# A change to a kernel

A Trainium2 kernel in raw Bass. Each change is traced through the code before it is run; then its result is given, and at the end why.

## The inputs

The reference program's inputs, by name, type and shape:

~~~text
L0_attn_x: float32 [1, 1024, 256]
L0_attn_w_qkv: float32 [256, 768]
L0_attn_w_out: float32 [256, 256]
L0_attn_decay_param: float32 [16]
L0_ffn_router_w: float32 [8, 256]
L0_ffn_w_gate_up: float32 [8, 256, 1024]
L0_ffn_w_down: float32 [8, 512, 256]
L0_ffn_shared_gate_up: float32 [256, 1024]
L0_ffn_shared_down: float32 [512, 256]
~~~

## The kernel

This version passes the check below. Parts that the changes do not touch are left out, as marked.

~~~python
from contextlib import ExitStack
import concourse.bass as bass
from concourse import mybir
ALU = mybir.AluOpType
ACT = mybir.ActivationFunctionType
AX = mybir.AxisListType
F32 = mybir.dt.float32
F32R = mybir.dt.float32r
BF16 = mybir.dt.bfloat16
I32 = mybir.dt.int32
P = 128
HEADS = 16
EPS_LN = 1e-5
EPS_DEN = 1e-6
SLOTS = 144
HS = SLOTS // 2
WARM = 14
STRIP = 32
def build(nc, x, w_qkv, w_out, decay_param, router_w, w_gate_up, w_down, shared_gate_up, shared_down, out):
    _, T, D = x.shape
    E, _, F2 = w_gate_up.shape
    F = F2 // 2
    NT = T // P
    KC = D // P
    FC = F // P
    NH = T // 512
    TH = NT // NH
    HC = HEADS // KC
    HD = D // HEADS
    TILES = (T + E * (SLOTS - 1)) // SLOTS
    STEPS = (T - 1) // SLOTS
    ROWS = (TILES + 3) * SLOTS
    x_rows = x.rearrange("a (i p) d -> p (a i) d", p=P)
    out_rows = out.rearrange("a (i p) d -> p (a i) d", p=P)
    sorted_rows = nc.dram_tensor("sorted_rows", (ROWS, D), F32, kind="Internal").ap()
    rden_rows = nc.dram_tensor("rden_rows", (NT * D, P), F32, kind="Internal").ap()
    den_rows = nc.dram_tensor("den_rows", (NT * HEADS, P), F32, kind="Internal").ap()
    with ExitStack() as ctx:
        def sb(name, shape, dt):
            return ctx.enter_context(nc.sbuf_tensor(name, shape, dt))
        def sem(name):
            return ctx.enter_context(nc.semaphore(name))
        ident = sb("ident", [P, P], F32)
        before = sb("before", [P, P], BF16)
        ones = sb("ones", [P, P], BF16)
        nothing = sb("nothing", [P, P], BF16)
        eps = sb("eps", [P, 1], F32)
        root_eps = sb("root_eps", [P, 1], F32)
        head_of = sb("head_of", [P, STRIP], F32)
        spread = sb("spread", [HEADS, KC, P], F32)
        em = sb("em", [P, E], F32)
        em_int = sb("em_int", [P, E], I32)
        steps_int = sb("steps_int", [P, E, STEPS + 1], I32)
        steps = sb("steps", [P, E, STEPS + 1], F32)
        restart = sb("restart", [P, E, NT], F32)
        ones8 = sb("ones8", [P, E], F32)
        ZK = 16
        ZW = ROWS * D // P // ZK
        zeros = sb("zeros", [P, ZW], F32)
        x_sb = sb("x_sb", [P, NT, D], F32)
# ... lines 61 to 84 left out
        base = sb("base", [P, E], F32)
# ... lines 86 to 99 left out
        decay = sb("decay", [P, KC], F32)
        ez = sb("ez", [P, 2, 512], F32)
        rz = sb("rz", [P, 2, 512], F32)
        q_sb = sb("q_sb", [P, KC, T], F32)
        ksum = sb("ksum", [P, KC, T], F32)
        kvsum = sb("kvsum", [P, KC, T], F32)
        den = sb("den", [NT * HEADS, P], F32)
        rden = sb("rden", [NT * HEADS, P], F32)
        att_hi = sb("att_hi", [P, KC, T], F32R)
        att_lo = sb("att_lo", [P, KC, T], F32R)
        sgu = sb("sgu", [P, KC, F2], F32)
        sgu_hi = sb("sgu_hi", [P, KC, F2], F32R)
        sgu_lo = sb("sgu_lo", [P, KC, F2], F32R)
        sdn = sb("sdn", [P, FC, D], F32)
# ... lines 114 to 126 left out
        sdn_hi = second_hi[:, 0:FC * D].rearrange("p (f d) -> p f d", f=FC)
        sdn_lo = second_lo[:, 0:FC * D].rearrange("p (f d) -> p f d", f=FC)
        wout_hi = second_hi[:, FC * D:(FC + KC) * D].rearrange("p (c d) -> p c d", c=KC)
        wout_lo = second_lo[:, FC * D:(FC + KC) * D].rearrange("p (c d) -> p c d", c=KC)
        h_sb = sgu[:, 0, :].rearrange("p (b t) -> p b t", b=2)
        den_h = sgu[:, 1, 0:512]
        act_sb = rz
        silu_early = early[:, 2 * D:].rearrange("p (b t) -> p b t", b=2)
        def silu_of(k):
            return (act_sb if k == LAST else silu_early)[:, k % 2, :]
        rspread = ksum
        y_tok = q_sb[:, :, :].rearrange("p c (j d) -> p (c j) d", d=D)
        ps = ctx.enter_context(nc.psum_tensor("ps", [P, 8, 512], F32))
        ROUTE = 6
        logit_ps = ps[:, 7, 0:NT * 2 * E].rearrange("p (i h e) -> p e i h", h=2, e=E)
        rank_ps = ps[:, ROUTE, 128:128 + NT * E]
        count_ps = ps[:, ROUTE, 192:192 + NT * E]
# ... lines 144 to 157 left out
        s_const = sem("s_const")
# ... lines 159 to 196 left out
        s_q = sem("s_q")
        s_qkv_sum = sem("s_qkv_sum")
        s_qk = sem("s_qk")
        s_den = sem("s_den")
        s_rden = sem("s_rden")
        s_denc = sem("s_denc")
        s_denst = sem("s_denst")
        s_denld = sem("s_denld")
        s_rdram = sem("s_rdram")
        s_spread = sem("s_spread")
        s_att = sem("s_att")
        s_atth = sem("s_atth")
        s_attl = sem("s_attl")
        s_shi = sem("s_shi")
        s_slo = sem("s_slo")
# ... lines 212 to 221 left out
        s_xgc = sem("s_xgc")
        s_gup = sem("s_gup")
        s_silu = sem("s_silu")
        s_hr = sem("s_hr")
# ... lines 226 to 231 left out
        s_gather = [sem(f"s_gather{i}") for i in range(NT)]
        s_acc = sem("s_acc")
        s_sum = sem("s_sum")
        s_fin = sem("s_fin")
        s_out = sem("s_out")
        s_dve = sem("s_dve")
        block = ctx.enter_context(nc.Block())
        gu_dram = w_gate_up.rearrange("e (c p) n -> e p c n", p=P)
        dn_dram = w_down.rearrange("e (c p) n -> e p c n", p=P)
        LAST = NH * FC - 1
        gate_bank = [4, 0, 2, 4, 0, 2, 4, 2]
        DEN = 6
        bank_user = {3: 0, 4: 1, 5: 2, 6: 3}
        def three(o, w_hi, w_lo, m_hi, m_lo, start, stop):
            nc.tensor.matmul(o, w_hi, m_hi, start=start, stop=False)
            nc.tensor.matmul(o, w_hi, m_lo, start=False, stop=False)
            return nc.tensor.matmul(o, w_lo, m_hi, start=False, stop=stop)
        @block.sync
        def _(sp):
            def x_load(n):
                two = slice(2 * n, 2 * n + 2)
                sp.dma_start(x_sb[:, two, :], x_rows[:, two, :]).then_inc(s_x[n - TH // 2], 16)
            def w_load(j, s_w):
                cols = slice(j * D, (j + 1) * D)
                sp.dma_start(wqkv[:, :, cols], w_qkv.rearrange("(c p) n -> p c n", p=P)[:, :, cols]).then_inc(s_w, 16)
            for i in range(0, TH, 2):
                sp.dma_start(x_sb[:, i, :], x_rows[:, i, :]).then_inc(s_xt[i], 16)
            w_load(1, s_wk)
            sp.wait_ge(s_xt[TH - 2], 16)
            sp.wait_ge(s_xt[TH - 1], 16)
            w_load(2, s_wv)
            x_load(2)
# ... lines 264 to 266 left out
            sp.dma_start(sgu[:, :, :], shared_gate_up.rearrange("(c p) n -> p c n", p=P)).then_inc(s_sgu, 16)
            sp.wait_ge(s_const, 1)
            sp.dma_start(sorted_rows.rearrange("r d -> (r d)").rearrange("(p k w) -> p k w", p=P, k=ZK),
                         zeros[:, :].unsqueeze(1).broadcast_to([P, ZK, ZW])).then_inc(s_zero, 16)
            sp.dma_start(sdn[:, :, :], shared_down.rearrange("(c p) n -> p c n", p=P)).then_inc(s_sdn, 16)
            sp.dma_start(wout[:, :, :], w_out.rearrange("(c p) n -> p c n", p=P)).then_inc(s_wout, 16)
# ... lines 273 to 276 left out
            def sorted_load(t):
                sp.dma_start(xg, sorted_rows[bass.ds(t * SLOTS + SLOTS, SLOTS), :].rearrange("(j p) d -> p j d", p=HS)).then_inc(s_xg, 16)
            def rows_of(e):
                ends.append(sp.value_load(plan[0:1, e:e + 1], min_val=e + 1, max_val=TILES))
                with sp.Fori(ends[e - 1] if e else 0, ends[e]) as t:
                    sp.wait_ge(s_xgT, t + 2)
                    sorted_load(t + 2)
            def refill(e):
                p = e % 2
                rows_of(e)
                done = ends[e]
                sp.wait_ge(s_gup, 2 * done)
                sp.dma_start(gu[p][:, :, :], gu_dram[e + 2]).then_inc(s_gu[p], 16)
                sp.wait_ge(s_down, done)
                sp.dma_start(dn[p][:, :, :], dn_dram[e + 2]).then_inc(s_dn[p], 16)
            sp.wait_ge(s_scatter, 16 * NT)
            sp.wait_ge(s_wlk, 1)
            sp.wait_ge(s_wlv, 1)
            sp.wait_ge(s_wlq, 1)
            sp.dma_start(xg, sorted_rows[SLOTS:2 * SLOTS, :].rearrange("(j p) d -> p j d", p=HS)).then_inc(s_xg0, 16)
            sp.wait_ge(s_denc, 1)
            for g in range(NH * KC):
                sp.dma_start(den_rows.rearrange("(n i c h) t -> n c h i t", n=NH, c=KC, h=HC)[g // KC, g % KC],
                             den_h[g * STRIP:g * STRIP + HC, :].rearrange("h (i t) -> h i t", t=P)).then_inc(s_denst, 16)
            sp.wait_ge(s_plan, 1)
            sp.wait_ge(s_xgT, 1)
            sp.dma_start(xg, sorted_rows[2 * SLOTS:3 * SLOTS, :].rearrange("(j p) d -> p j d", p=HS)).then_inc(s_xg, 16)
            for e in range(E - 2):
                refill(e)
            for e in range(E - 2, E):
                rows_of(e)
            sp.wait_ge(s_xg, 16 * ends[7] + 16)
            for i in range(NT):
                sp.wait_ge(s_fin, i + 1)
                sp.dma_start(out_rows[:, i, :], x_sb[:, i, :]).then_inc(s_out, 16)
            sp.wait_ge(s_out, 16 * NT)
        @block.gpsimd
        def _(pool):
            pool.memset(eps[:, :], EPS_LN)
            pool.memset(zeros[:, :], 0.0).then_inc(s_const, 1)
            pool.memset(ident[:, :], 0.0).then_inc(s_const, 1)
            pool.memset(ones[:, :], 1.0).then_inc(s_const, 1)
            pool.memset(nothing[:, :], 0.0)
            pool.memset(head_of[:, :], 1.0).then_inc(s_const, 1)
            pool.memset(spread[:, :, :], 1.0).then_inc(s_const, 1)
            pool.wait_ge(s_const, 5)
            pool.affine_select(out=ident[:, :], in_=ident[:, :], compare_op=ALU.not_equal, fill=1.0,
                               base=0, pattern=[[-1, P]], channel_multiplier=1).then_inc(s_const, 1)
            pool.affine_select(out=before[:, :], in_=nothing[:, :], compare_op=ALU.is_gt, fill=-1.0,
                               base=0, pattern=[[1, P]], channel_multiplier=-1).then_inc(s_const, 1)
            pool.affine_select(out=head_of[:, :], in_=head_of[:, :], compare_op=ALU.is_ge, fill=0.0,
                               base=0, pattern=[[-HD, STRIP]], channel_multiplier=1).then_inc(s_const, 1)
            pool.affine_select(out=spread[:, :, :], in_=spread[:, :, :], compare_op=ALU.is_ge, fill=0.0,
                               base=0, pattern=[[P, KC], [1, P]], channel_multiplier=-HD).then_inc(s_const, 1)
            pool.wait_ge(s_const, 9)
            pool.affine_select(out=head_of[:, :], in_=head_of[:, :], compare_op=ALU.is_ge, fill=0.0,
                               base=HD - 1, pattern=[[HD, STRIP]], channel_multiplier=-1).then_inc(s_const, 1)
            pool.affine_select(out=spread[:, :, :], in_=spread[:, :, :], compare_op=ALU.is_ge, fill=0.0,
                               base=HD - 1, pattern=[[-P, KC], [-1, P]], channel_multiplier=HD).then_inc(s_const, 1)
            pool.iota(em_int[:, :], pattern=[[1, E]], base=-E, channel_multiplier=0).then_inc(s_const, 1)
            pool.iota(steps_int[:, :, :], pattern=[[0, E], [SLOTS, STEPS + 1]], base=0,
                      channel_multiplier=0).then_inc(s_const, 1)
            pool.memset(restart[:, :, :], 1.0).then_inc(s_const, 1)
            pool.memset(ones8[:, :], 1.0).then_inc(s_const, 1)
            pool.memset(yT[:, :, :], 0.0).then_inc(s_yT, 1)
            pool.memset(yrow[:, :, :, :], 0.0).then_inc(s_yrow, 1)
            pool.wait_ge(s_const, 15)
            pool.memset(restart[:, :, 0:1], 0.0).then_inc(s_const, 1)
            pool.tensor_copy(em[:, :], em_int[:, :]).then_inc(s_const, 1)
            pool.tensor_copy(steps[:, :, 1:], steps_int[:, :, 1:]).then_inc(s_const, 1)
            pool.memset(steps[:, :, 0:1], -1.0).then_inc(s_const, 1)
            pool.wait_ge(s_whq, 1)
            pool.tensor_tensor(wqkv_lo[:, :, 0:D], wqkv[:, :, 0:D], wqkv_hi[:, :, 0:D].bitcast(F32), ALU.subtract).then_inc(s_wlq, 1)
            pool.wait_ge(s_zero, 16)
            pool.wait_ge(s_slot, 1)
            for i in range(NT):
                pool.wait_ge(s_xs, i + 1)
                pool.indirect_dma_start(sorted_rows, bass.IndirectOffsetOnAxis(ap=slot_row[:, i:i + 1], axis=0),
                                        xn[:, i, :], None).then_inc(s_scatter, 16)
            pool.wait_ge(s_plan, 1)
            total = pool.value_load(plan[0:1, E - 1:E], min_val=E, max_val=TILES)
            def row_store(t, b):
                pool.wait_ge(s_yrow, t + 2)
                pool.dma_start(sorted_rows[bass.ds(t * SLOTS, SLOTS), :].rearrange("(j p) d -> p j d", p=HS), yrow[:, b, :, :]).then_inc(s_ystore[b], 16)
# ... lines 361 to 364 left out
            row_store(total, 0)
            pool.wait_ge(s_qkv_sum, KC)
            with pool.Fori(E - 1, total) as t:
                pool.wait_ge(s_ystore[1], 16 * t - 16 * (E // 2 - 1))
# ... lines 369 to 371 left out
            for i in range(NT):
                pool.indirect_dma_start(y_tok[:, i, :], None, sorted_rows,
                                        bass.IndirectOffsetOnAxis(ap=slot_row[:, i:i + 1], axis=0)).then_inc(s_gather[i], 16)
            for i in range(NT):
                pool.wait_ge(s_gather[i], 16)
        @block.scalar
        def _(act):
            A = nc.scalar.activation
            def norm(n):
                act.wait_ge(s_rstd, n + 1)
                for i in range(n * TH + 3, (n + 1) * TH):
                    A(xn[:, i, :], x_sb[:, i, :], ACT.Identity, scale=rstd[:, i:i + 1], bias=shift[:, i:i + 1]).then_inc(s_xna, 1)
            def x_hi(n):
                for c in range(KC):
                    act.wait_ge(s_xT, n * KC + c + 1)
                    A(xT_hi[:, c, n * 512:(n + 1) * 512], ps[:, 4 + c, :], ACT.Copy).then_inc(s_xhi, 1)
            for i in range(1, TH, 2):
                act.dma_start(x_sb[:, i, :], x_rows[:, i, :]).then_inc(s_xt[i], 16)
            act.dma_start(router[:, :], router_w).then_inc(s_router, 16)
            act.dma_start(dec_in[:, :], decay_param.rearrange("(h o) -> h o", o=1)).then_inc(s_dec, 16)
            act.wait_ge(s_const, 1)
            A(root_eps[:, :], eps[:, :], ACT.Sqrt)
            act.wait_ge(s_var, 1)
# ... lines 395 to 411 left out
            def scale_tokens(tiles):
                act.wait_ge(s_xT, NH * KC)
                act.wait_ge(s_slot, 1)
                for i in tiles:
                    A(xn[:, i, :], xn[:, i, :], ACT.Identity, scale=gate[:, i:i + 1]).then_inc(s_xs, 1)
            for a in range(2 * NH):
                for j, t in ((0, 3 * a), (1, 3 * a + 2)):
# ... lines 419 to 422 left out
                    act.wait_ge(s_relu, 2 * a + j + 1)
                    A(ez[:, j, :], rz[:, j, :], ACT.Exp, scale=-1.0).then_inc(s_er, 1)
                    if t == 2:
                        act.wait_ge(s_wlk, 1)
                        act.wait_ge(s_wlv, 1)
                        act.wait_ge(s_wlq, 1)
                        act.wait_ge(s_lrow, NH)
                        A(lrow[:, 1, :], ps[0:2 * E, ROUTE, :], ACT.Copy).then_inc(s_lcopy, 1)
                    if t in (2, 5):
                        c = t // 3
                        act.wait_ge(s_sgu, 16)
                        A(sgu_hi[:, c, :], sgu[:, c, :], ACT.Copy).then_inc(s_shi, 1)
                    if t == 5:
                        act.wait_ge(s_top, 1)
                        A(gexp[:, :], top[:, :], ACT.Exp, scale=-1.0).then_inc(s_gexp, 1)
                    if t in (8, 9):
                        scale_tokens({8: range(0, 3), 9: range(3, NT)}[t])
            def sorted_copy(done, bank):
                act.wait_ge(s_xgT, done)
                A(xgT[:, :, :], ps[:, bank, 0:KC * SLOTS].rearrange("p (c s) -> p c s", c=KC), ACT.Copy).then_inc(s_xgc, 1)
            def hidden_hi(k):
                act.wait_ge(s_sh, k + 1)
                A(hT_hi[k // FC][:, k % FC, :], h_sb[:, k % 2, :], ACT.Copy).then_inc(s_shh, 1)
            def gate_silu(k):
                act.wait_ge(s_sg, 2 * k + 1)
                if k >= 2:
                    act.wait_ge(s_sh, k - 1)
                A(silu_of(k), ps[:, gate_bank[k], :], ACT.Silu).then_inc(s_ss, 1)
            act.wait_ge(s_plan, 1)
            for k in range(LAST):
# ... lines 453 to 455 left out
                if k == FC - 1:
                    act.wait_ge(s_sdn, 16)
                    A(sdn_hi, sdn[:, :, :], ACT.Copy).then_inc(s_phi, 1)
                if k == FC:
                    act.wait_ge(s_wout, 16)
                    A(wout_hi, wout[:, :, :], ACT.Copy).then_inc(s_phi, 1)
                if k == LAST - 1:
                    sorted_copy(1, 7)
                if k >= 1:
                    hidden_hi(k - 1)
                if k == FC + 1:
                    act.wait_ge(s_den, 1)
                    A(den_h, ps[:, DEN, :], ACT.Copy).then_inc(s_denc, 1)
            def expert_tile(t):
                for h in range(2):
                    act.wait_ge(s_gup, 2 * t + (h + 1))
                    A(act_sb[:, h, 0:2 * SLOTS], ps[:, 2 * h, 0:2 * SLOTS], ACT.Silu).then_inc(s_silu, 1)
                sorted_copy(t + 2, 4)
                act.wait_ge(s_down, t + 1)
                A(yT[:, :, :], ps[:, 5:7, 0:SLOTS], ACT.Copy).then_inc(s_yT, 1)
            hidden_hi(LAST - 1)
            act.wait_ge(s_denst, 16 * NH * KC)
            act.dma_start(den[:, :], den_rows).then_inc(s_denld, 16)
            expert_tile(0)
            act.wait_ge(s_rden, 1)
            act.dma_start(rden_rows.rearrange("(q d) t -> q d t", d=HD), rden[:, :].unsqueeze(1).broadcast_to([NT * HEADS, HD, P])).then_inc(s_rdram, 16)
            expert_tile(1)
            expert_tile(2)
            act.wait_ge(s_rdram, 16)
            for c in range(KC):
                act.dma_start(rspread[:, c, :].rearrange("p (i t) -> p i t", i=NT),
                              rden_rows.rearrange("(i c p) t -> c p i t", c=KC, p=P)[c]).then_inc(s_spread, 16)
            expert_tile(3)
            expert_tile(4)
            for c in range(KC):
                act.wait_ge(s_att, c + 1)
                A(att_hi[:, c, :], kvsum[:, c, :], ACT.Copy).then_inc(s_atth, 1)
            expert_tile(5)
            expert_tile(6)
            with act.Fori(E - 1, total) as t:
                expert_tile(t)
            gate_silu(LAST)
            hidden_hi(LAST)
        @block.vector
        def _(dve):
            steps_done = [0]
            def mark(ins):
                steps_done[0] += 1
                ins.then_inc(s_dve, 1)
                return steps_done[0]
            def need(step):
                dve.wait_ge(s_dve, step)
            def link(ins):
                need(mark(ins))
            V = nc.vector
            def statistics(i):
                if i < TH:
                    dve.wait_ge(s_xt[i], 16)
                elif i % 2 == 0:
                    dve.wait_ge(s_x[(i - TH) // 2], 16)
                return V.bn_stats(bn[:, i, :], x_sb[:, i, :])
            def aggregate(i):
                return V.bn_aggr(mv[:, i, :], bn[:, i, :])
            def variances(n, tiles):
                for i in tiles:
                    ins = aggregate(i)
                ins.then_inc(s_var, 1)
                dve.wait_ge(s_var, n + 1)
                h = slice(n * TH, (n + 1) * TH)
                V.tensor_scalar(ve[:, h], mv[:, h, 1], EPS_LN, None, ALU.add)
            def normalise(n):
                h = slice(n * TH, (n + 1) * TH)
                dve.wait_ge(s_sd, n + 1)
                link(V.reciprocal(rs[:, h], sd[:, h]))
                link(V.scalar_tensor_tensor(rt[:, h], rs[:, h], -0.5, rs[:, h], ALU.mult, ALU.mult))
                link(V.tensor_tensor(rt[:, h], rt[:, h], ve[:, h], ALU.mult))
                link(V.scalar_tensor_tensor(rstd[:, h], rt[:, h], 1.5, rs[:, h], ALU.add, ALU.mult))
                V.scalar_tensor_tensor(shift[:, h], mv[:, h, 0], -1.0, rstd[:, h], ALU.mult, ALU.mult).then_inc(s_rstd, 1)
                for i in range(n * TH, n * TH + 3):
                    V.tensor_scalar(xn[:, i, :], x_sb[:, i, :], mv[:, i, 0:1], rstd[:, i:i + 1], ALU.subtract, ALU.mult).then_inc(s_xn, 1)
            def x_lo(n):
                cols = slice(n * 512, (n + 1) * 512)
                for c in range(KC):
                    dve.wait_ge(s_xhi, 2 * n + c + 1)
                    V.tensor_tensor(xT_lo[:, c, cols], ps[:, 4 + c, :], xT_hi[:, c, cols].bitcast(F32), ALU.subtract).then_inc(s_xlo, 1)
            def w_lo(j):
                cols = slice(j * D, (j + 1) * D)
                return V.tensor_tensor(wqkv_lo[:, :, cols], wqkv[:, :, cols], wqkv_hi[:, :, cols].bitcast(F32), ALU.subtract)
            em_b = em[:, :].unsqueeze(2).broadcast_to([P, E, NT])
            flat = "p e i -> p (e i)"
            def choose():
                dve.wait_ge(s_logit, 1)
                link(V.tensor_reduce(logits[:, :, :], logit_ps, AX.X, ALU.add))
                V.tensor_reduce(top[:, :], logits[:, :, :].rearrange("p e i -> p i e"), AX.X, ALU.max).then_inc(s_top, 1)
                dve.wait_ge(s_top, 1)
                link(V.tensor_tensor(is_top[:, :, :], logits[:, :, :], top[:, :].unsqueeze(1).broadcast_to([P, E, NT]), ALU.is_equal))
                dve.wait_ge(s_const, 18)
                link(V.tensor_tensor(cand[:, :, :], is_top[:, :, :], em_b, ALU.mult))
                link(V.tensor_reduce(first[:, :], cand[:, :, :].rearrange("p e i -> p i e"), AX.X, ALU.min))
                V.tensor_tensor(chosen[:, :, :], em_b, first[:, :].unsqueeze(1).broadcast_to([P, E, NT]), ALU.is_equal).then_inc(s_chosen, 1)
# ... lines 556 to 609 left out
            def half(a):
                return a % 2, slice(a // 2 * 512, (a // 2 + 1) * 512)
            def k_scan(a):
                c, cols = half(a)
                dve.wait_ge(s_kv, a + 1)
                dve.wait_ge(s_decay, 1)
                if a >= KC:
                    dve.wait_ge(s_ks, a - KC + 1)
                V.tensor_tensor_scan(ksum[:, c, cols], decay[:, c:c + 1].broadcast_to([P, 512]), ksum[:, c, cols],
                                     ksum[:, c, cols.start - 1:cols.start] if a >= KC else 0.0, ALU.mult, ALU.add).then_inc(s_ks, 1)
# ... lines 620 to 642 left out
            def kv_scan(a):
                c, cols = half(a)
                dve.wait_ge(s_kv, a + 1)
                if a >= KC:
                    dve.wait_ge(s_kvs, a - KC + 1)
                V.tensor_tensor_scan(kvsum[:, c, cols], decay[:, c:c + 1].broadcast_to([P, 512]), kvsum[:, c, cols],
                                     kvsum[:, c, cols.start - 1:cols.start] if a >= KC else 0.0, ALU.mult, ALU.add).then_inc(s_kvs, 1)
            def q_ksum(a):
                c, cols = half(a)
                dve.wait_ge(s_ks, 2 * NH)
                dve.wait_ge(s_q, a + 1)
                V.tensor_tensor(ksum[:, c, cols], q_sb[:, c, cols], ksum[:, c, cols], ALU.mult).then_inc(s_qk, 1)
            def hidden_lo(k):
                dve.wait_ge(s_shh, k + 1)
                V.tensor_tensor(hT_lo[k // FC][:, k % FC, :], h_sb[:, k % 2, :], hT_hi[k // FC][:, k % FC, :].bitcast(F32), ALU.subtract).then_inc(s_shl, 1)
            def hidden(k):
                dve.wait_ge(s_ss, k + 1)
                dve.wait_ge(s_sg, 2 * k + 2)
                if k >= 2:
                    dve.wait_ge(s_shl, k - 1)
                V.tensor_tensor(h_sb[:, k % 2, :], silu_of(k), ps[:, gate_bank[k] + 1, :], ALU.mult).then_inc(s_sh, 1)
            dve.wait_ge(s_slo, KC)
            dve.wait_ge(s_plan, 1)
# ... lines 666 to 679 left out
            def rows_copy(t, b, stored):
                dve.wait_ge(s_yback, t + 1)
                if stored is not None:
                    dve.wait_ge(s_ystore[b], stored)
                V.tensor_copy(yrow[:, b, :, :].rearrange("p j d -> p (j d)"), ps[0:HS, 7, :]).then_inc(s_yrow, 1)
            def expert_tile(t, b, stored):
                for h in range(2):
                    dve.wait_ge(s_silu, 2 * t + (h + 1))
                    V.tensor_tensor(hr[:, 2 * h:2 * h + 2, :].rearrange("p f s -> p (f s)"), act_sb[:, h, 0:2 * SLOTS],
                                    ps[:, 2 * h + 1, 0:2 * SLOTS], ALU.mult).then_inc(s_hr, 1)
                    if h == 0:
                        rows_copy(t, b, stored)
            def first_tile(t):
                expert_tile(t, t % 2, 16 * (t // 2) if t >= 2 else None)
            first_tile(0)
            dve.wait_ge(s_denld, 16)
            link(V.tensor_scalar(den[:, :], den[:, :], EPS_DEN, None, ALU.max))
            V.reciprocal(rden[:, :], den[:, :]).then_inc(s_rden, 1)
            kv_scan(2)
            first_tile(1)
            kv_scan(3)
            dve.wait_ge(s_phi, 2)
            V.tensor_tensor(sdn_lo, sdn[:, :, :], sdn_hi.bitcast(F32), ALU.subtract).then_inc(s_plo, 1)
            first_tile(2)
            for c in range(KC):
                dve.wait_ge(s_kvs, 2 * NH)
                V.tensor_tensor(kvsum[:, c, :], q_sb[:, c, :], kvsum[:, c, :], ALU.mult).then_inc(s_qkv_sum, 1)
            first_tile(3)
            V.tensor_tensor(wout_lo, wout[:, :, :], wout_hi.bitcast(F32), ALU.subtract).then_inc(s_plo, 1)
            first_tile(4)
            dve.wait_ge(s_spread, 16 * KC)
            dve.wait_ge(s_qkv_sum, KC)
            for c in range(KC):
                V.tensor_tensor(kvsum[:, c, :], kvsum[:, c, :], rspread[:, c, :], ALU.mult).then_inc(s_att, 1)
            first_tile(5)
            for c in range(KC):
                dve.wait_ge(s_atth, c + 1)
                V.tensor_tensor(att_lo[:, c, :], kvsum[:, c, :], att_hi[:, c, :].bitcast(F32), ALU.subtract).then_inc(s_attl, 1)
            first_tile(6)
            with dve.Fori(E - 1, total) as t:
                expert_tile(t, 1, 16 * t - 16 * (E // 2))
            rows_copy(total, 0, 16 * (E // 2))
            hidden(LAST)
            hidden_lo(LAST)
            for i in range(NT + TH):
                if i < NT:
                    dve.wait_ge(s_gather[i], 16)
                    V.tensor_tensor(x_sb[:, i, :], x_sb[:, i, :], y_tok[:, i, :], ALU.add).then_inc(s_sum, 1)
                if i >= TH:
                    dve.wait_ge(s_acc, i - TH + 1)
                    dve.wait_ge(s_sum, i - TH + 1)
                    V.tensor_tensor(x_sb[:, i - TH, :], x_sb[:, i - TH, :], ps[:, i - TH, 0:D], ALU.add).then_inc(s_fin, 1)
        @block.tensor
        def _(pe):
            mm = nc.tensor.matmul
            tr = nc.tensor.transpose
            def transpose_tokens(n):
                if n:
                    pe.wait_ge(s_xlo, 2)
                for c in range(KC):
                    for j in (0, 3, 1, 2):
                        if c == 0:
                            if j == 3:
                                pe.wait_ge(s_xna, n + 1)
                            else:
                                pe.wait_ge(s_xn, 3 * n + j + 1)
                        ins = tr(ps[:, 4 + c, j * P:(j + 1) * P], xn[:, n * TH + j, c * P:(c + 1) * P], ident[:, :])
                    ins.then_inc(s_xT, 1)
# ... lines 748 to 760 left out
            def transpose_logits():
                pe.wait_ge(s_lcopy, NH)
                pe.wait_ge(s_decay, 1)
                for i in range(NT):
                    n, j = i // TH, i % TH
                    ins = tr(ps[:, 7, i * 2 * E:(i + 1) * 2 * E], lrow[:, n, j * P:(j + 1) * P], ident[0:2 * E, 0:2 * E])
                ins.then_inc(s_logit, 1)
            def ranks():
                pe.wait_ge(s_chosen, 1)
                pick = chosen[:, :, :].rearrange("p e i -> p (e i)")
                mm(rank_ps, before[:, :], pick, start=True, stop=True)
                mm(count_ps, ones[:, :], pick, start=True, stop=True).then_inc(s_rank, 1)
            def qkv_tile(t):
                a, j = t // 3, (1, 2, 0)[t % 3]
# ... lines 775 to 787 left out
                def hi_hi():
                    for kc in range(KC):
                        if t == 0:
                            pe.wait_ge(s_xhi, kc + 1)
                        mm(o, wqkv_hi[:, kc, cols], xT_hi[:, kc, rows], start=(kc == 0), stop=False)
                def hi_lo(last):
                    for kc in range(KC):
                        if t == 0:
                            pe.wait_ge(s_xlo, kc + 1)
                        ins = mm(o, wqkv_hi[:, kc, cols], xT_lo[:, kc, rows], start=False, stop=last and kc == KC - 1)
                    return ins
                def lo_hi(last):
                    if t < 3:
                        pe.wait_ge((s_wlk, s_wlv, s_wlq)[t], 1)
                    for kc in range(KC):
                        ins = mm(o, wqkv_lo[:, kc, cols], xT_hi[:, kc, rows], start=False, stop=last and kc == KC - 1)
                    return ins
# ... lines 805 to 812 left out
            def shared_tile(k, u):
                n, f = k // FC, k % FC
                if k == 1:
                    pe.wait_ge((s_q, s_k)[u], (3, 4)[u])
                if k == 2:
                    pe.wait_ge((s_kv, s_q)[u], 4)
                if k in bank_user:
                    pe.wait_ge((s_ss, s_sh)[u], bank_user[k] + 1)
                for kc in range(KC):
                    if k == 0:
                        pe.wait_ge(s_slo, kc + 1)
                    if (k, u, kc) == (LAST - 1, 1, 1):
                        transpose_sorted(7, s_xg0, 16)
                    if (k, u, kc) == (LAST, 0, 1):
                        pe.wait_ge(s_yrow, total + 1)
                        transpose_back(total + 1)
                    col = u * F + f * P
                    ins = three(ps[:, gate_bank[k] + u, :], sgu_hi[:, kc, col:col + P], sgu_lo[:, kc, col:col + P],
                                xT_hi[:, kc, n * 512:(n + 1) * 512], xT_lo[:, kc, n * 512:(n + 1) * 512], kc == 0, kc == KC - 1)
                ins.then_inc(s_sg, 1)
            def head_sums():
                pe.wait_ge(s_qk, NH * KC)
                for g in range(NH * KC):
                    n, c = g // KC, g % KC
                    ins = mm(ps[g * STRIP:(g + 1) * STRIP, DEN, :], head_of[:, :], ksum[:, c, n * 512:(n + 1) * 512], start=True, stop=True)
                ins.then_inc(s_den, 1)
            def transpose_sorted(bank, s_load, loaded):
                pe.wait_ge(s_load, loaded)
                for c in range(KC):
                    for j in range(2):
                        col = c * SLOTS + j * HS
                        ins = tr(ps[:, bank, col:col + HS], xg[:, j, c * P:(c + 1) * P], ident[0:HS, 0:HS])
                ins.then_inc(s_xgT, 1)
            def transpose_back(copied):
                pe.wait_ge(s_yT, copied)
                for c in range(KC):
                    for j in range(2):
                        ins = tr(ps[0:HS, 7, j * D + c * P:j * D + (c + 1) * P], yT[:, c, j * HS:(j + 1) * HS], ident[:, :])
                ins.then_inc(s_yback, 1)
            pe.wait_ge(s_const, 3)
            with pe.Fori(0, WARM) as _i:
                mm(ps[:, 0, :], ones[:, :], ones[:, :].unsqueeze(1).broadcast_to([P, 4, P]), start=True, stop=True)
            pe.wait_ge(s_const, 11)
            pe.wait_ge(s_router, 16)
            for c in range(KC):
# ... lines 858 to 879 left out
            def read_end():
                e = len(ends)
                ends.append(pe.value_load(plan[0:1, e:e + 1], min_val=e + 1, max_val=TILES))
# ... lines 883 to 891 left out
            for e in range(E):
                p = e % 2
                pe.wait_ge(s_gu[p], 16 * (e // 2) + 16)
                with pe.Fori(ends[e - 1] if e else 0, ends[e]) as t:
                    pe.wait_ge(s_xgc, t + 1)
                    for h in range(2):
                        if e == 0 and h == 1:
                            pe.wait_ge(s_denc, 1)
                        for u in range(2):
                            for f in (2 * h, 2 * h + 1):
# ... lines 902 to 913 left out
                    for h in range(2):
                        pe.wait_ge(s_hr, 2 * t + (h + 1))
                        for c in range(KC):
                            for f in (2 * h, 2 * h + 1):
# ... lines 918 to 921 left out
            def shared_down(i, fs):
                n, rows = i // TH, slice(i % TH * P, (i % TH + 1) * P)
                for f in fs:
                    three(ps[:, i, 0:D], hT_hi[n][:, f, rows], hT_lo[n][:, f, rows], sdn_hi[:, f, :], sdn_lo[:, f, :], f == 0, False)
            def attention_out(i):
                rows = slice(i * P, (i + 1) * P)
                for c in range(KC):
                    ins = three(ps[:, i, 0:D], att_hi[:, c, rows], att_lo[:, c, rows], wout_hi[:, c, :], wout_lo[:, c, :], False, c == KC - 1)
                ins.then_inc(s_acc, 1)
            shared_tile(LAST, 0)
            shared_tile(LAST, 1)
            pe.wait_ge(s_shl, LAST)
            pe.wait_ge(s_plo, 1)
            for i in range(NT):
                if i == 2:
                    pe.wait_ge(s_sh, NH * FC)
                if i == 4:
                    pe.wait_ge(s_shl, NH * FC)
                    pe.wait_ge(s_xgc, total + 1)
                if i == 7:
                    pe.wait_ge(s_yrow, total + 2)
                shared_down(i, range(FC))
            pe.wait_ge(s_plo, 2)
            pe.wait_ge(s_attl, KC)
            for i in range(NT):
                attention_out(i)
_INS = ['L0_attn_x', 'L0_attn_w_qkv', 'L0_attn_w_out', 'L0_attn_decay_param', 'L0_ffn_router_w', 'L0_ffn_w_gate_up',
        'L0_ffn_w_down', 'L0_ffn_shared_gate_up', 'L0_ffn_shared_down']
_OUTS = [((1, 1024, 256), 'float32')]
def kernel(**inputs):
# ... lines 952 to 957 left out
    for name in _INS:
        a = _np.ascontiguousarray(inputs[name])
        arrays[f"in_{name}_dram"] = a
        args.append(nc.dram_tensor(f"in_{name}_dram", a.shape, _mybir.dt.from_np(a.dtype), kind="ExternalInput").ap())
    for i, (shape, dtype) in enumerate(_OUTS):
        dt = _mybir.dt.from_np(_np.dtype(dtype))
        args.append(nc.dram_tensor(f"out_{i}_dram", shape, dt, kind="ExternalOutput").ap())
# ... lines 965 to 968 left out
~~~

## The check

Each version is built for the chip and then run in the instruction-level simulator with its race detector on. The run must end, and the outputs must be finite and agree with the reference within bounds. A version can fail by a data race, a semaphore race, a deadlock, NaN or inf, wrong values, a read of memory that it has not written, or a refusal by the build. The simulator fills memory that was never written with NaN and refuses most reads of bytes that still belong to an earlier tile. The race detector takes semaphore waits and drains, with what follows from them, as order. Queue order serves between TensorE's matmuls and transposes, except in the row-tile case below; on another engine it does not order a compute instruction's write after an earlier compute instruction's read, whatever the distance. It also counts as data races, when nothing orders them, two engines on one PSUM bank and 32-partition quadrant, reads included; two matmuls from different row tiles of one tiling mode into one bank and quadrant; and two Pool instructions in which different Q7 cores both read or both write the same 16 partitions, the cores being counted from each operand's start partition. A wait on an engine's compute instruction covers its earlier compute instructions. Most reads of SBUF or PSUM bytes last written under another tensor's name are refused, padding included.

## Change 1, to the kernel above

~~~diff
--- before.py
+++ after.py
@@ -33,8 +33,6 @@
     x_rows = x.rearrange("a (i p) d -> p (a i) d", p=P)
     out_rows = out.rearrange("a (i p) d -> p (a i) d", p=P)
     sorted_rows = nc.dram_tensor("sorted_rows", (ROWS, D), F32, kind="Internal").ap()
-    rden_rows = nc.dram_tensor("rden_rows", (NT * D, P), F32, kind="Internal").ap()
-    den_rows = nc.dram_tensor("den_rows", (NT * HEADS, P), F32, kind="Internal").ap()
     with ExitStack() as ctx:
         def sb(name, shape, dt):
             return ctx.enter_context(nc.sbuf_tensor(name, shape, dt))
@@ -46,7 +44,11 @@
         nothing = sb("nothing", [P, P], BF16)
         eps = sb("eps", [P, 1], F32)
         root_eps = sb("root_eps", [P, 1], F32)
-        head_of = sb("head_of", [P, STRIP], F32)
+        head_of = sb("head_of", [P, P // HC, HC], F32)
+        head_row = sb("head_row", [P, P], F32R)
+        low_row4 = sb("low_row4", [P, P // STRIP], F32)
+        low_row = sb("low_row", [P, 1], F32)
+        high_row = sb("high_row", [P, 1], F32)
         spread = sb("spread", [HEADS, KC, P], F32)
         em = sb("em", [P, E], F32)
         em_int = sb("em_int", [P, E], I32)
@@ -103,8 +105,6 @@
         q_sb = sb("q_sb", [P, KC, T], F32)
         ksum = sb("ksum", [P, KC, T], F32)
         kvsum = sb("kvsum", [P, KC, T], F32)
-        den = sb("den", [NT * HEADS, P], F32)
-        rden = sb("rden", [NT * HEADS, P], F32)
         att_hi = sb("att_hi", [P, KC, T], F32R)
         att_lo = sb("att_lo", [P, KC, T], F32R)
         sgu = sb("sgu", [P, KC, F2], F32)
@@ -130,11 +130,11 @@
         wout_lo = second_lo[:, FC * D:(FC + KC) * D].rearrange("p (c d) -> p c d", c=KC)
         h_sb = sgu[:, 0, :].rearrange("p (b t) -> p b t", b=2)
         den_h = sgu[:, 1, 0:512]
+        rden = ksum[:, 0, 0:512]
         act_sb = rz
         silu_early = early[:, 2 * D:].rearrange("p (b t) -> p b t", b=2)
         def silu_of(k):
             return (act_sb if k == LAST else silu_early)[:, k % 2, :]
-        rspread = ksum
         y_tok = q_sb[:, :, :].rearrange("p c (j d) -> p (c j) d", d=D)
         ps = ctx.enter_context(nc.psum_tensor("ps", [P, 8, 512], F32))
         ROUTE = 6
@@ -200,9 +200,10 @@
         s_den = sem("s_den")
         s_rden = sem("s_rden")
         s_denc = sem("s_denc")
-        s_denst = sem("s_denst")
-        s_denld = sem("s_denld")
-        s_rdram = sem("s_rdram")
+        s_hrow = sem("s_hrow")
+        s_hrowc = sem("s_hrowc")
+        s_rhigh = sem("s_rhigh")
+        s_rsplit = sem("s_rsplit")
         s_spread = sem("s_spread")
         s_att = sem("s_att")
         s_atth = sem("s_atth")
@@ -241,6 +242,11 @@
         LAST = NH * FC - 1
         gate_bank = [4, 0, 2, 4, 0, 2, 4, 2]
         DEN = 6
+        HROW = 4
+        spread_bank = [0, 1, 4, 5]
+        att_of_bank = {0: 1, 1: 2, 4: 3, 5: 4}
+        rden_hi = att_hi[:, 0, 0:512]
+        rden_split = att_lo[:, 0, 0:512]
         bank_user = {3: 0, 4: 1, 5: 2, 6: 3}
         def three(o, w_hi, w_lo, m_hi, m_lo, start, stop):
             nc.tensor.matmul(o, w_hi, m_hi, start=start, stop=False)
@@ -294,10 +300,6 @@
             sp.wait_ge(s_wlv, 1)
             sp.wait_ge(s_wlq, 1)
             sp.dma_start(xg, sorted_rows[SLOTS:2 * SLOTS, :].rearrange("(j p) d -> p j d", p=HS)).then_inc(s_xg0, 16)
-            sp.wait_ge(s_denc, 1)
-            for g in range(NH * KC):
-                sp.dma_start(den_rows.rearrange("(n i c h) t -> n c h i t", n=NH, c=KC, h=HC)[g // KC, g % KC],
-                             den_h[g * STRIP:g * STRIP + HC, :].rearrange("h (i t) -> h i t", t=P)).then_inc(s_denst, 16)
             sp.wait_ge(s_plan, 1)
             sp.wait_ge(s_xgT, 1)
             sp.dma_start(xg, sorted_rows[2 * SLOTS:3 * SLOTS, :].rearrange("(j p) d -> p j d", p=HS)).then_inc(s_xg, 16)
@@ -317,20 +319,20 @@
             pool.memset(ident[:, :], 0.0).then_inc(s_const, 1)
             pool.memset(ones[:, :], 1.0).then_inc(s_const, 1)
             pool.memset(nothing[:, :], 0.0)
-            pool.memset(head_of[:, :], 1.0).then_inc(s_const, 1)
+            pool.memset(head_of[:, :, :], 1.0).then_inc(s_const, 1)
             pool.memset(spread[:, :, :], 1.0).then_inc(s_const, 1)
             pool.wait_ge(s_const, 5)
             pool.affine_select(out=ident[:, :], in_=ident[:, :], compare_op=ALU.not_equal, fill=1.0,
                                base=0, pattern=[[-1, P]], channel_multiplier=1).then_inc(s_const, 1)
             pool.affine_select(out=before[:, :], in_=nothing[:, :], compare_op=ALU.is_gt, fill=-1.0,
                                base=0, pattern=[[1, P]], channel_multiplier=-1).then_inc(s_const, 1)
-            pool.affine_select(out=head_of[:, :], in_=head_of[:, :], compare_op=ALU.is_ge, fill=0.0,
-                               base=0, pattern=[[-HD, STRIP]], channel_multiplier=1).then_inc(s_const, 1)
+            pool.affine_select(out=head_of[:, :, :], in_=head_of[:, :, :], compare_op=ALU.is_ge, fill=0.0,
+                               base=0, pattern=[[0, P // HC], [-HD, HC]], channel_multiplier=1).then_inc(s_const, 1)
             pool.affine_select(out=spread[:, :, :], in_=spread[:, :, :], compare_op=ALU.is_ge, fill=0.0,
                                base=0, pattern=[[P, KC], [1, P]], channel_multiplier=-HD).then_inc(s_const, 1)
             pool.wait_ge(s_const, 9)
-            pool.affine_select(out=head_of[:, :], in_=head_of[:, :], compare_op=ALU.is_ge, fill=0.0,
-                               base=HD - 1, pattern=[[HD, STRIP]], channel_multiplier=-1).then_inc(s_const, 1)
+            pool.affine_select(out=head_of[:, :, :], in_=head_of[:, :, :], compare_op=ALU.is_ge, fill=0.0,
+                               base=HD - 1, pattern=[[0, P // HC], [HD, HC]], channel_multiplier=-1).then_inc(s_const, 1)
             pool.affine_select(out=spread[:, :, :], in_=spread[:, :, :], compare_op=ALU.is_ge, fill=0.0,
                                base=HD - 1, pattern=[[-P, KC], [-1, P]], channel_multiplier=HD).then_inc(s_const, 1)
             pool.iota(em_int[:, :], pattern=[[1, E]], base=-E, channel_multiplier=0).then_inc(s_const, 1)
@@ -345,6 +347,13 @@
             pool.tensor_copy(em[:, :], em_int[:, :]).then_inc(s_const, 1)
             pool.tensor_copy(steps[:, :, 1:], steps_int[:, :, 1:]).then_inc(s_const, 1)
             pool.memset(steps[:, :, 0:1], -1.0).then_inc(s_const, 1)
+            pool.memset(low_row4[:, :], 1.0).then_inc(s_const, 1)
+            pool.wait_ge(s_const, 20)
+            pool.affine_select(out=low_row4[:, :], in_=low_row4[:, :], compare_op=ALU.is_ge, fill=0.0,
+                               base=-HC, pattern=[[-STRIP, P // STRIP]], channel_multiplier=1).then_inc(s_const, 1)
+            pool.wait_ge(s_const, 21)
+            pool.affine_select(out=low_row4[:, :], in_=low_row4[:, :], compare_op=ALU.is_ge, fill=0.0,
+                               base=2 * HC - 1, pattern=[[STRIP, P // STRIP]], channel_multiplier=-1).then_inc(s_const, 1)
             pool.wait_ge(s_whq, 1)
             pool.tensor_tensor(wqkv_lo[:, :, 0:D], wqkv[:, :, 0:D], wqkv_hi[:, :, 0:D].bitcast(F32), ALU.subtract).then_inc(s_wlq, 1)
             pool.wait_ge(s_zero, 16)
@@ -466,6 +475,8 @@
                 if k == FC + 1:
                     act.wait_ge(s_den, 1)
                     A(den_h, ps[:, DEN, :], ACT.Copy).then_inc(s_denc, 1)
+                    act.wait_ge(s_hrow, 1)
+                    A(head_row[:, :], ps[:, HROW, 0:P], ACT.Copy).then_inc(s_hrowc, 1)
             def expert_tile(t):
                 for h in range(2):
                     act.wait_ge(s_gup, 2 * t + (h + 1))
@@ -474,28 +485,27 @@
                 act.wait_ge(s_down, t + 1)
                 A(yT[:, :, :], ps[:, 5:7, 0:SLOTS], ACT.Copy).then_inc(s_yT, 1)
             hidden_hi(LAST - 1)
-            act.wait_ge(s_denst, 16 * NH * KC)
-            act.dma_start(den[:, :], den_rows).then_inc(s_denld, 16)
             expert_tile(0)
-            act.wait_ge(s_rden, 1)
-            act.dma_start(rden_rows.rearrange("(q d) t -> q d t", d=HD), rden[:, :].unsqueeze(1).broadcast_to([NT * HEADS, HD, P])).then_inc(s_rdram, 16)
             expert_tile(1)
             expert_tile(2)
-            act.wait_ge(s_rdram, 16)
-            for c in range(KC):
-                act.dma_start(rspread[:, c, :].rearrange("p (i t) -> p i t", i=NT),
-                              rden_rows.rearrange("(i c p) t -> c p i t", c=KC, p=P)[c]).then_inc(s_spread, 16)
             expert_tile(3)
             expert_tile(4)
-            for c in range(KC):
-                act.wait_ge(s_att, c + 1)
-                A(att_hi[:, c, :], kvsum[:, c, :], ACT.Copy).then_inc(s_atth, 1)
+            act.wait_ge(s_rden, 4)
+            A(rden_hi, rden, ACT.Identity, scale=high_row[:, 0:1]).then_inc(s_rhigh, 1)
             expert_tile(5)
             expert_tile(6)
             with act.Fori(E - 1, total) as t:
                 expert_tile(t)
+            def attention_hi(g):
+                c, cols = g % KC, slice(g // KC * 512, (g // KC + 1) * 512)
+                act.wait_ge(s_att, g + 1)
+                A(att_hi[:, c, cols], kvsum[:, c, cols], ACT.Copy).then_inc(s_atth, 1)
+            attention_hi(0)
             gate_silu(LAST)
+            attention_hi(1)
+            attention_hi(2)
             hidden_hi(LAST)
+            attention_hi(3)
         @block.vector
         def _(dve):
             steps_done = [0]
@@ -689,15 +699,29 @@
                                     ps[:, 2 * h + 1, 0:2 * SLOTS], ALU.mult).then_inc(s_hr, 1)
                     if h == 0:
                         rows_copy(t, b, stored)
+            def head_reciprocals(part):
+                cols = slice(part * P, (part + 1) * P)
+                V.reciprocal(rden[:, cols], den_h[:, cols]).then_inc(s_rden, 1)
+            def attention(g):
+                c, cols = g % KC, slice(g // KC * 512, (g // KC + 1) * 512)
+                dve.wait_ge(s_spread, g + 1)
+                dve.wait_ge(s_qkv_sum, KC)
+                V.tensor_tensor(kvsum[:, c, cols], kvsum[:, c, cols], ps[:, spread_bank[g], :], ALU.mult).then_inc(s_att, 1)
+            def attention_lo(g):
+                c, cols = g % KC, slice(g // KC * 512, (g // KC + 1) * 512)
+                dve.wait_ge(s_spread, NH * KC)
+                dve.wait_ge(s_atth, g + 1)
+                V.tensor_tensor(att_lo[:, c, cols], kvsum[:, c, cols], att_hi[:, c, cols].bitcast(F32), ALU.subtract).then_inc(s_attl, 1)
             def first_tile(t):
                 expert_tile(t, t % 2, 16 * (t // 2) if t >= 2 else None)
             first_tile(0)
-            dve.wait_ge(s_denld, 16)
-            link(V.tensor_scalar(den[:, :], den[:, :], EPS_DEN, None, ALU.max))
-            V.reciprocal(rden[:, :], den[:, :]).then_inc(s_rden, 1)
+            dve.wait_ge(s_denc, 1)
+            link(V.tensor_scalar(den_h, den_h, EPS_DEN, None, ALU.max))
+            head_reciprocals(0)
             kv_scan(2)
             first_tile(1)
             kv_scan(3)
+            head_reciprocals(1)
             dve.wait_ge(s_phi, 2)
             V.tensor_tensor(sdn_lo, sdn[:, :, :], sdn_hi.bitcast(F32), ALU.subtract).then_inc(s_plo, 1)
             first_tile(2)
@@ -705,30 +729,41 @@
                 dve.wait_ge(s_kvs, 2 * NH)
                 V.tensor_tensor(kvsum[:, c, :], q_sb[:, c, :], kvsum[:, c, :], ALU.mult).then_inc(s_qkv_sum, 1)
             first_tile(3)
+            head_reciprocals(2)
+            dve.wait_ge(s_const, 22)
+            link(V.tensor_reduce(low_row[:, :], low_row4[:, :], AX.X, ALU.add))
+            link(V.tensor_scalar(high_row[:, :], low_row[:, :], -2.0, 1.0, ALU.mult, ALU.add))
             V.tensor_tensor(wout_lo, wout[:, :, :], wout_hi.bitcast(F32), ALU.subtract).then_inc(s_plo, 1)
             first_tile(4)
-            dve.wait_ge(s_spread, 16 * KC)
-            dve.wait_ge(s_qkv_sum, KC)
-            for c in range(KC):
-                V.tensor_tensor(kvsum[:, c, :], kvsum[:, c, :], rspread[:, c, :], ALU.mult).then_inc(s_att, 1)
+            head_reciprocals(3)
             first_tile(5)
-            for c in range(KC):
-                dve.wait_ge(s_atth, c + 1)
-                V.tensor_tensor(att_lo[:, c, :], kvsum[:, c, :], att_hi[:, c, :].bitcast(F32), ALU.subtract).then_inc(s_attl, 1)
+            dve.wait_ge(s_rhigh, 1)
+            V.scalar_tensor_tensor(rden_split, rden, low_row[:, 0:1], rden_hi.bitcast(F32), ALU.mult, ALU.add).then_inc(s_rsplit, 1)
             first_tile(6)
             with dve.Fori(E - 1, total) as t:
                 expert_tile(t, 1, 16 * t - 16 * (E // 2))
+            attention(0)
             rows_copy(total, 0, 16 * (E // 2))
+            attention(1)
+            attention(2)
             hidden(LAST)
+            attention(3)
             hidden_lo(LAST)
-            for i in range(NT + TH):
-                if i < NT:
-                    dve.wait_ge(s_gather[i], 16)
-                    V.tensor_tensor(x_sb[:, i, :], x_sb[:, i, :], y_tok[:, i, :], ALU.add).then_inc(s_sum, 1)
-                if i >= TH:
-                    dve.wait_ge(s_acc, i - TH + 1)
-                    dve.wait_ge(s_sum, i - TH + 1)
-                    V.tensor_tensor(x_sb[:, i - TH, :], x_sb[:, i - TH, :], ps[:, i - TH, 0:D], ALU.add).then_inc(s_fin, 1)
+            for g in range(NH * KC):
+                attention_lo(g)
+            def rows_add(i):
+                dve.wait_ge(s_gather[i], 16)
+                V.tensor_tensor(x_sb[:, i, :], x_sb[:, i, :], y_tok[:, i, :], ALU.add).then_inc(s_sum, 1)
+            def dense_add(i):
+                dve.wait_ge(s_acc, i + 1)
+                dve.wait_ge(s_sum, i + 1)
+                V.tensor_tensor(x_sb[:, i, :], x_sb[:, i, :], ps[:, i, 0:D], ALU.add).then_inc(s_fin, 1)
+            for i in range(TH + 1):
+                rows_add(i)
+            for i in range(NT):
+                dense_add(i)
+                if 0 < i < TH:
+                    rows_add(i + TH)
         @block.tensor
         def _(pe):
             mm = nc.tensor.matmul
@@ -834,8 +869,16 @@
                 pe.wait_ge(s_qk, NH * KC)
                 for g in range(NH * KC):
                     n, c = g // KC, g % KC
-                    ins = mm(ps[g * STRIP:(g + 1) * STRIP, DEN, :], head_of[:, :], ksum[:, c, n * 512:(n + 1) * 512], start=True, stop=True)
+                    ins = mm(ps[g * STRIP:(g + 1) * STRIP, DEN, :], head_of[:, 0:STRIP // HC, :].rearrange("p b h -> p (b h)"),
+                             ksum[:, c, n * 512:(n + 1) * 512], start=True, stop=True)
                 ins.then_inc(s_den, 1)
+                tr(ps[:, HROW, 0:P], head_of[:, :, :].rearrange("p b h -> p (b h)"), ident[:, :]).then_inc(s_hrow, 1)
+            def spread_reciprocals(gs):
+                pe.wait_ge(s_rsplit, 1)
+                pe.wait_ge(s_hrowc, 1)
+                for g in gs:
+                    rows = slice(g * STRIP, g * STRIP + 2 * HC)
+                    mm(ps[:, spread_bank[g], :], head_row[rows, :], rden_split[rows, :], start=True, stop=True).then_inc(s_spread, 1)
             def transpose_sorted(bank, s_load, loaded):
                 pe.wait_ge(s_load, loaded)
                 for c in range(KC):
@@ -928,21 +971,27 @@
                 for c in range(KC):
                     ins = three(ps[:, i, 0:D], att_hi[:, c, rows], att_lo[:, c, rows], wout_hi[:, c, :], wout_lo[:, c, :], False, c == KC - 1)
                 ins.then_inc(s_acc, 1)
+            pe.wait_ge(s_silu, 2 * total)
+            pe.wait_ge(s_hr, 2 * total)
+            pe.wait_ge(s_xgc, total + 1)
+            spread_reciprocals(range(NH * KC - 1))
             shared_tile(LAST, 0)
+            spread_reciprocals([NH * KC - 1])
             shared_tile(LAST, 1)
             pe.wait_ge(s_shl, LAST)
             pe.wait_ge(s_plo, 1)
             for i in range(NT):
+                if i in att_of_bank:
+                    pe.wait_ge(s_att, att_of_bank[i])
                 if i == 2:
                     pe.wait_ge(s_sh, NH * FC)
                 if i == 4:
                     pe.wait_ge(s_shl, NH * FC)
-                    pe.wait_ge(s_xgc, total + 1)
                 if i == 7:
                     pe.wait_ge(s_yrow, total + 2)
                 shared_down(i, range(FC))
             pe.wait_ge(s_plo, 2)
-            pe.wait_ge(s_attl, KC)
+            pe.wait_ge(s_attl, NH * KC)
             for i in range(NT):
                 attention_out(i)
 _INS = ['L0_attn_x', 'L0_attn_w_qkv', 'L0_attn_w_out', 'L0_attn_decay_param', 'L0_ffn_router_w', 'L0_ffn_w_gate_up',
~~~

### Trace

1. Hunks in order.
- The DRAM tensors `rden_rows` and `den_rows` go. `head_of` becomes [128,16,8]; `head_row`, `low_row4`, `low_row` and `high_row` are new.
- `den`, `rden` and `rspread` go; `rden = ksum[:, 0, 0:512]`.
- Semaphores: `s_denst`, `s_denld`, `s_rdram` go; `s_hrow`, `s_hrowc`, `s_rhigh`, `s_rsplit` arrive.
- `HROW = 4`, `spread_bank = [0,1,4,5]`; `rden_hi` and `rden_split` lie in `att_hi` and `att_lo`.
- SP: the `den_rows` stores go. Pool: new selects, `s_const` up to 22.
- ACT: bank 4 copied to `head_row`; DMAs removed; `attention_hi` by quarter.
- DVE: reciprocals in four parts, split, `attention`, `attention_lo`, new order of final adds.
- PE: a transpose into bank 4, `spread_reciprocals`, waits before the last shared tile.

2. Sizes: T=1024, D=256, KC=2, NT=8, NH=2, TH=4, HC=8, HD=16. `gate_bank` has 8 entries, so FC=4 and LAST=7.

3. `s_const`: five memsets, four selects (9), then two selects, two iotas and two memsets (15), then four more (19). The new memset makes 20, and the selects make 21 and 22, each behind its wait. DVE waits for 22. The count fits. PE's wait for 11 covers both `head_of` selects.

4. Are the masks right? `head_of[p,b,h]` keeps 1 where 0 <= p-16h <= 15, so each 8-column block is the head indicator. The first 32 columns are four copies, so every strip row of bank 6 holds a real sum. `low_row4[p,j]` is 1 where 8 <= p-32j <= 15. `high_row = 1 - 2*low_row`. High rows hold hi; low rows hold -hi in `rden_hi`, then rden-hi in `rden_split`. A matmul over rows 32g to 32g+15 adds hi and lo for head r%8. The arithmetic is right.

5. Reused SBUF. `rden` overwrites `ksum[:,0,0:512]` after `dve.wait_ge(s_denc, 1)`; ACT's copy waited for `s_den`, which follows the four PE reads. `attention_hi(0)` overwrites `rden_hi` after `s_att` 1, later on DVE than the split that reads it. `attention_lo(0)` overwrites `rden_split` after `s_spread` 4, so after all PE reads. `high_row` is ready before `s_rden` 4, because part 3 comes later on DVE. These close.

6. Late spread banks. Banks 0 and 1 are read by `Silu` and the `hr` multiply; PE waits `s_silu` and `s_hr` at `2 * total`. Bank 4 is read by `sorted_copy`; `s_xgc` counts one early copy plus `total`, so `total + 1` covers it. Bank 5 is read by the `yT` copy. g=3 is issued after `shared_tile(LAST, 0)`, which calls `transpose_back(total + 1)`; `s_yT` is one memset plus `total` copies. Closed. `shared_down` into banks 0, 1, 4, 5 waits `s_att` 1, 2, 3, 4. That matches g = 0, 1, 2, 3.

7. Can the tail lock up? DVE: attention(0), rows_copy, attention(1), attention(2), hidden(7), attention(3). ACT: attention_hi(0), silu(7), hi(1), hi(2), hidden_hi(7), hi(3). hidden(7) needs silu(7), which needs only `s_att` 1 and PE's gate half. PE sends spread 3 between the two halves without waiting on hidden(7). hidden_lo(7) follows hidden_hi(7), which needs `s_sh` 8. `s_attl` reaches 4. No cycle.

8. Final adds: rows_add 0..4 first, then 5, 6, 7 after dense_add 1, 2, 3. dense_add(5) waits `s_sum` 6, already reached. Closed.

9. The early bank, `HROW = 4`. Writer: `tr(ps[:, HROW, 0:P], ...).then_inc(s_hrow, 1)` at the end of `head_sums`. Reader: ACT, in iteration `k == FC + 1` = 5, after the den copy: `A(head_row[:, :], ps[:, HROW, 0:P], ACT.Copy).then_inc(s_hrowc, 1)`. Who uses bank 4 around it? `gate_bank[3]` = 4 and `gate_bank[6]` = 4. What holds `shared_tile(6, 0)` back until ACT has read bank 4?

10. The printed `shared_tile` with k=6, u=0 waits `(s_ss, s_sh)[0]` at `bank_user[6] + 1` = 4. `s_ss` 4 is the Silu of k=3, issued by ACT two iterations before the `head_row` copy. The kc loop adds no wait for (6, 0): `s_slo` is for k=0, and `transpose_sorted` is for u=1. The only PE wait on `s_hrowc` is in `spread_reciprocals`, after the expert loops. `s_denc` would not help either, since it fires on the copy before this one.

11. The call of `head_sums` is in left-out lines, so both placements are tested. The diff leaves those lines unchanged, so they cannot wait on `s_hrowc`. An older semaphore would need an ACT increment after the `head_row` copy and before bank 4 is written again. The printed ACT increments after it are `sorted_copy` and `hidden_hi(5)` of iteration 6; the Silu of k=6 itself needs the write. `sorted_copy(1, 7)` needs the transpose issued inside `shared_tile(6, 1)`, later than (6, 0).

12. Placement before `shared_tile(6, 0)`: PE transposes into bank 4, then starts the gate matmuls into the same bank on all quadrants, with no order against ACT's read of columns 0 to 127. PE queue order covers only PE's own two writes. The Trainium skill's PSUM page says a TensorE write and a ScalarE read on one bank and quadrant collide, and that the chip does not arbitrate. That is both a write after an unordered read and a bank conflict.

13. Placement after `shared_tile(6, 0)`: ACT waits for `s_hrow` in iteration 5, before the Silu of k=6, so the transpose would replace 128 columns of gate values and give wrong values. The placement before tile 6 fits better: ACT consumes den at the end of iteration 5, and bank 4 then looks idle between tiles 3 and 6. Order of the transpose against Silu(3) depends on DVE's unprinted place for `q_ksum`; it is not needed for the finding.

14. Weighing. The masks, late banks, SBUF aliases and the tail close. Bank 4 at tile 6 has no closing line under either placement. The forecast is a data race between ACT's `head_row` copy and PE's `shared_tile(6, 0)`. Wrong values are the second possibility, if the hidden call follows tile 6.

Verdict before the run: it fails with a data race (chance of passing: 13 in 100).

### Result

The version failed with a data race.

~~~text
PsumBankConflict: PSUM bank conflict (core 0): Activation READ(ps) and the earlier PE WRITE(ps) both use PSUM bank 4, partitions 0-31, and nothing orders them: the earlier instruction is PE instruction #203 and engine Activation is only synchronized with PE instructions through #195.
Prior Instruction I-1529 :  PE Matmult out=[dt.float32@ps_set+2048:[[4096, 128], [1, 512]]] in=[dt.float32r@xT_lo_set+512:[[2048, 128], [1, 512]], dt.float32r@sgu_hi_set+256:[[2048, 128], [1, 128]]] start_tensor_calc=False stop_tensor_calc=False tile_size=(128, 128) tile_position=(0, 0) 
Current Instruction I-671 : ACT Activation wait:S[s_hrow]>=1 out=[dt.float32r@head_row_set:[[128, 128], [1, 128]]] in=[dt.float32@ps_set+2048:[[4096, 128], [1, 128]], 0, 1, 0] func=ActivationFunctionType.Copy  update:S[s_hrowc]++1
~~~

## Trying a fix

Steps 9 to 12 found this fault. Activation I-671 is the `head_row` copy; PE #203, I-1529, writes bank 4 from `sgu_hi_set+256` and `xT_lo_set+512`: tile 6's gate half. `shared_tile(6, 0)` must wait for `s_hrowc`; moving `HROW` would need another free bank.

~~~diff
--- before.py
+++ after.py
@@ -854,4 +854,6 @@
                 if k in bank_user:
                     pe.wait_ge((s_ss, s_sh)[u], bank_user[k] + 1)
+                if (k, u) == (LAST - 1, 0):
+                    pe.wait_ge(s_hrowc, 1)
                 for kc in range(KC):
                     if k == 0:
~~~

ACT's read of bank 4 now ends before tile 6 writes it. The message shows the copy already past `s_hrow` with the transpose issued earlier, so the wait should not lock up; what ACT needs first, `s_sh` 5, comes from tile 4. The left-out DVE order is the remaining doubt there. A second risk is a fault hidden in the late spread banks or in the narrow matmuls of 16 rows, though those traced closed. Chance of passing: 80 in 100.

The patched version passed the check.

The run confirms the cause and the forecast: with `shared_tile(6, 0)` waiting for `s_hrowc`, the check passes; the patched version was not run on a chip. The patch cures the fault and keeps the whole change. It gives up the overlap of tile 6's gate matmuls with ACT's two copies, because the `head_row` copy follows the den copy. The left-out DVE order, named as a doubt, caused no deadlock.

## Why change 1 failed

The rule comes from the check: two engines may not use one PSUM bank and quadrant unordered, reads included. Before the change, the wait for `s_ss` at 4 protected these lines, since Silu(3) was the last printed reader of bank 4 before tile 6.

A chip can be harmed: the Trainium skill's PSUM page says a TensorE write and a ScalarE read on one bank and quadrant at the same time raise `PSUM_COLLISION`, with readers mostly getting wrong data. Not run there.

The trace in hindsight. The forecast was right. Step 10 decided it, with the placement of step 12. Steps 11 to 13 rested on the left-out call of `head_sums` and tested both placements. The message settles this: the copy waits for `s_hrow`, and ACT's order reaches only to a PE instruction before the conflicting one, so the transpose comes before that matmul of tile 6, as step 13 preferred. Step 13's wrong-values branch falls away. The order against Silu(3), left open in step 13, is not named by the message. Steps 3 to 8 closed masks, late banks, aliases and the tail; the patched version keeps all those lines and passes, which fits, within the simulator.

To carry over. When a change parks a new result in a PSUM bank between two existing users, find the next writer of that bank and check that a wait at or before that write covers the new reader, not just the previous user's reader. The new write needs the same order after the previous user's reader.
